# A change to a kernel

A Trainium2 kernel in Tile for eight cores. Each change is traced through the code before it is run; then its result is given, and at the end why.

## The kernel

This version passes the check below. Lines that stand in the diff are not repeated here, as marked.

~~~python
from contextlib import ExitStack
import concourse.bass as bass
import concourse.tile as tile
from concourse import mybir
BF = mybir.dt.bfloat16
F32 = mybir.dt.float32
ACTF = mybir.ActivationFunctionType
ALU = mybir.AluOpType
AX = mybir.AxisListType
EPS = 1e-5
C8 = ("core_a", "core_b", "hbm")
NB = 8
def input_shard_spec():
    return {
        "x": (C8, None, None),
        "adj": (C8, None, None),
        "L1_gnn_conv2_w": ("core_a", "core_b", None),
        "L1_gnn_w_ih": ("hbm", ("core_a", "core_b")),
    }
def kernel(tc, ins, outs):
    nc = tc.nc
    out = outs[0]
# ... lines 23 to 30 stand in the diff
        ps = ctx.enter_context(tc.tile_pool(name="ps", bufs=8, space=bass.MemoryType.PSUM))
        def bank(dt=F32):
# ... lines 33 to 69 stand in the diff
        voff = {}
        r = 0
        for n in vec_names:
            a = ins[n]
            k = 1
            for s in a.shape:
# ... lines 76 to 118 stand in the diff
        hhT = cst.tile([128, 2, 6, 128], BF, name="hhT")
        def prep_small(w):
            bk = bank(BF)
            for ic in range(2):
                for oc in range(2):
                    nc.tensor.transpose(bk[:, ic * 256 + oc * 128: ic * 256 + oc * 128 + 128],
                                        wnat[:, w, oc, ic * 128:ic * 128 + 128], ident[:])
            nc.scalar.copy(wT[:, w].rearrange("p a b -> p (a b)"), bk[:, 0:512])
        def prep_gru():
            bk = bank(BF)
            for j in range(3):
                nc.tensor.transpose(bk[:, j * 128:j * 128 + 128], ihnat[:, j], ident[:])
            nc.scalar.copy(gmine[:].rearrange("p k o -> p (k o)"), bk[:, 0:384])
        def prep_hh():
            for c in range(2):
                bk = bank(BF)
# ... lines 135 to 151 stand in the diff
        def gw(k, gi, oc):
            j = gi * 2 + oc
            if k >= 4:
                return hhT[:, k - 4, j]
            return gall[:, 2 * k + j // 3, (j % 3) * 128:(j % 3) * 128 + 128]
        vc = cst.tile([128, 64], F32, name="vc")
        vd = cst.tile([128, 32], F32, name="vd")
        wse = cst.tile([128, 2, 3], BF, name="wse")
        BN1S, BN1B, BN2B, BR, BZ, BNI, BNH = 0, 2, 6, 8, 10, 12, 14
        def prep_vec():
            def V(n, i=0, k=2):
                o = voff["L1_gnn_" + n] + i
                return vc[:, o:o + k]
            bk = bank(BF)
            nc.tensor.transpose(bk[:, 0:64], vrow[:], ident[0:64, 0:64])
            nc.vector.tensor_copy(vc[:], bk[:, 0:64])
            nc.vector.tensor_copy(wse[:].rearrange("p c s -> p s c"), V("w_se", 0, 6).rearrange("p (s c) -> p s c", c=2))
# ... lines 169 to 196 stand in the diff
                    for t in range(2):
# ... lines 198 to 223 stand in the diff
                    og = pg[:, fc * 256:fc * 256 + 256]
                    lw = [u[:, 2 * i + mc, fc * 128:fc * 128 + 128] for mc in range(2)]
                    nc.tensor.matmul(og, lw[0], ats[p][:, i, 0], start=True, stop=False)
                    nc.tensor.matmul(og[:, 0:128], lw[0], ident[:], start=False, stop=False)
# ... lines 228 to 262 stand in the diff
        HW = 274
        hps = [cst.tile([128, 2, 2, HW], BF, name=f"hp{i}") for i in range(2)]
        Fs = [cst.tile([128, 4, 128], BF, name=f"F{i}") for i in range(2)]
        TAs = [cst.tile([128, 512], BF, name=f"TA{i}") for i in range(2)]
# ... lines 267 to 273 stand in the diff
                gp.memset(TAs[i][:], 0.0)
                gp.memset(TBs[i][:], 0.0)
        st4 = {}
        def conv1(p):
            hT, hp = hTs[p], hps[p % 2]
            for oc in range(2):
                b1 = bank()
                for ic in range(2):
                    nc.tensor.matmul(b1[:], wT[:, 1, ic, oc * 128:oc * 128 + 128], hT[:, ic].rearrange("p b t n -> p (b t n)"),
                                     start=(ic == 0), stop=(ic == 1))
                for b in range(2):
# ... lines 285 to 290 stand in the diff
            nc.vector.tensor_sub(Tv[0], hpv[:, :, 0:272], hpv[:, :, 2:274])
# ... lines 292 to 317 stand in the diff
            sq = wk.tile([128, 4, 1], F32, name="sq")
            nc.vector.tensor_copy(s[:], pss[:, 0:12].rearrange("p (j k) -> p j k", k=3))
            g = gp
            g.tensor_copy(Fp[:, :, 0:3], s[:])
            g.tensor_copy(Fp[:, :, 3:6], s[:])
            g.tensor_tensor(Fp[:, :, 6:9], s[:], Fp[:, :, 0:3], op=ALU.subtract)
            g.tensor_tensor(sq3[:], s[:], s[:], op=ALU.mult)
            g.tensor_tensor(sq[:], sq3[:, :, 0:1], sq3[:, :, 1:2], op=ALU.add)
            g.tensor_tensor(sq[:], sq[:], sq3[:, :, 2:3], op=ALU.add)
            g.tensor_copy(Fp[:, :, 9:10], sq[:])
            g.tensor_tensor(Fp[:, :, 10:11], sq[:], Fp[:, :, 9:10], op=ALU.subtract)
            g.tensor_tensor(Fp[:, :, 64:67], Fp[:, :, 0:3], Fp[:, :, 0:3], op=ALU.add)
# ... lines 330 to 345 stand in the diff
                    nc.tensor.matmul(pd[:, mt * 256:mt * 256 + 256], TA[:, i * 256 + mt * 128:i * 256 + mt * 128 + 128],
                                     TB[:, i * 256:i * 256 + 256], start=True, stop=True)
                A = wk.tile([128, 2, 256], BF, name="A")
                nc.scalar.activation(A[:].rearrange("p a b -> p (a b)"), pd[:], ACTF.Exp)
# ... lines 350 to 355 stand in the diff
                    for mt in range(2):
                        nc.tensor.matmul(pn[:, i * 256:i * 256 + 256], msg[:, 2 * i + mt, dc * 128:dc * 128 + 128], As[i][:, mt],
                                         start=(mt == 0), stop=(mt == 1))
                nc.scalar.copy(xn[:, dc], pn[:])
        def conv2(p):
            hT, T = hTs[p], st4[p, "T"]
            src = [(T[0], 0), (T[1], 0), (T[2], 0), (T[0], 1)]
# ... lines 363 to 372 stand in the diff
                            tt, off = src[k]
                            o0 = 3 * g + off
                            rhs = tt[:, ic, :, o0:o0 + 255:2]
                            nc.tensor.matmul(dst[k], c2w(g, k, ic, oc), rhs, start=first, stop=(k in (1, 2) and g == 5 and ic == 1))
# ... lines 377 to 461 stand in the diff
~~~

## The check

Each version is built for the chip and then run in the instruction-level simulator with its race detector on. The run must end, and the outputs must be finite and agree with the reference within bounds. A version can fail by a data race, a semaphore race, a deadlock, NaN or inf, wrong values, a read of memory that it has not written, or a refusal by the build. The simulator fills memory that was never written with NaN and refuses most reads of bytes that still belong to an earlier tile. Tile gives a tile its slot at its first write; tiles of one tag take their slots in the order in which the code first writes them, while other ready work may be reordered; a deadlock over slots is found when the kernel is built.

## Change 1, to the kernel above

~~~diff
--- before.py
+++ after.py
@@ -23,8 +23,10 @@
     x_d, adj_d = ins["x"], ins["adj"]
     groups = [list(range(8))]
     gp = nc.gpsimd
-    quad = gp.partition_id() // 4
-    half = nc.vector.partition_id() % 2
+    half = nc.scalar.partition_id() % 2
+    vq = nc.vector.partition_id()
+    vhalf = vq % 2
+    vquad = vq // 4
     with ExitStack() as ctx:
         cst = ctx.enter_context(tc.tile_pool(name="cst", bufs=1))
         wk = ctx.enter_context(tc.tile_pool(name="wk", bufs=2))
@@ -33,37 +35,47 @@
             n = 512 if dt == F32 else 1024
             return ps.tile([128, n], dt, name="bk", tag="bk")
         CW = 128 * 17
-        c2nat = cst.tile([128, 2 * CW], BF, name="c2nat")
-        nc.sync.dma_start(out=c2nat[:, 0:CW], in_=ins["L1_gnn_conv2_w"].rearrange("o i k -> o (i k)"))
+        c2nat = cst.tile([128, CW], BF, name="c2nat")
         x = cst.tile([128, NB, 2, 256], BF, name="x")
         adj = cst.tile([128, NB, 2, 256], BF, name="adj")
         wnat = cst.tile([128, 3, 2, 256], BF, name="wnat")
-        def load_pair(p):
-            sl = slice(2 * p, 2 * p + 2)
-            nc.scalar.dma_start(out=adj[:, sl].rearrange("p b t m -> p b (t m)"), in_=adj_d[sl].rearrange("b (p t) m -> p b (t m)", p=128))
-            nc.sync.dma_start(out=x[:, sl].rearrange("p b t m -> p b (t m)"), in_=x_d[sl].rearrange("b (p t) m -> p b (t m)", p=128))
-        load_pair(0)
-        bnown = cst.tile([128, 2], BF, name="bnown")
-        gp.dma_start(out=bnown[:, 0:1], in_=ins["L1_gnn_bn2_g"][bass.ds(quad * 128, 128)].unsqueeze(1))
-        gp.dma_start(out=bnown[:, 1:2], in_=ins["L1_gnn_bn2_v"][bass.ds(quad * 128, 128)].unsqueeze(1))
-        nc.scalar.dma_start(out=wnat[:, 0], in_=ins["L0_gnn_W"].rearrange("(t p) f -> p t f", p=128))
-        brow = cst.tile([1, 515], BF, name="brow")
-        nc.sync.dma_start(out=brow[:, 0:256], in_=ins["L0_gnn_b"][:].unsqueeze(0))
-        load_pair(1)
+        bnall = cst.tile([128, 2, 2], BF, name="bnall")
+        brow = cst.tile([128, 515], BF, name="brow")
         ihnat = cst.tile([128, 3, 128], BF, name="ihnat")
         hhnat = cst.tile([128, 6, 256], BF, name="hhnat")
-        nc.sync.dma_start(out=ihnat[:], in_=ins["L1_gnn_w_ih"].rearrange("(j p) i -> p j i", p=128))
+        vrow = cst.tile([64, 128], BF, name="vrow")
+        def load_adj(eng, p):
+            sl = slice(2 * p, 2 * p + 2)
+            eng.dma_start(out=adj[:, sl].rearrange("p b t m -> p b (t m)"), in_=adj_d[sl].rearrange("b (p t) m -> p b (t m)", p=128))
+        def load_x(eng, p):
+            sl = slice(2 * p, 2 * p + 2)
+            eng.dma_start(out=x[:, sl].rearrange("p b t m -> p b (t m)"), in_=x_d[sl].rearrange("b (p t) m -> p b (t m)", p=128))
+        nc.vector.memset(vrow[:], 0.0)
+        nc.vector.memset(brow[:], 0.0)
+        mhalf = cst.tile([128, 8], F32, name="mhalf")
+        nc.vector.memset(mhalf[:], -0.5)
+        sel = cst.tile([128, 2], F32, name="sel")
+        nc.vector.memset(sel[:, 0:1], 1.0)
+        nc.vector.memset(sel[:, 1:2], 0.0)
+        ones = cst.tile([128, 128], BF, name="ones")
+        nc.vector.memset(ones[:], 0.0)
+        nc.vector.memset(ones[0:1, :], 1.0)
         ident = cst.tile([128, 128], BF, name="ident")
         gp.memset(ident[:], 1.0)
         gp.affine_select(out=ident[:], in_=ident[:], compare_op=ALU.is_equal, fill=0.0,
                          base=0, pattern=[[-1, 128]], channel_multiplier=1)
-        ones = cst.tile([1, 128], BF, name="ones")
-        nc.vector.memset(ones[:], 1.0)
-        mhalf = cst.tile([128, 8], F32, name="mhalf")
-        nc.vector.memset(mhalf[:], -0.5)
-        nc.vector.memset(c2nat[:, CW:], 0.0)
-        vrow = cst.tile([64, 128], BF, name="vrow")
-        nc.vector.memset(vrow[:], 0.0)
+        load_adj(nc.scalar, 0)
+        load_x(nc.sync, 0)
+        nc.scalar.dma_start(out=c2nat[:], in_=ins["L1_gnn_conv2_w"].rearrange("o i k -> o (i k)"))
+        nc.sync.dma_start(out=bnall[:, 0], in_=ins["L1_gnn_bn2_g"].rearrange("(c p) -> p c", p=128))
+        nc.sync.dma_start(out=bnall[:, 1], in_=ins["L1_gnn_bn2_v"].rearrange("(c p) -> p c", p=128))
+        nc.sync.dma_start(out=wnat[:, 0], in_=ins["L0_gnn_W"].rearrange("(t p) f -> p t f", p=128))
+        load_adj(nc.scalar, 1)
+        load_x(nc.sync, 1)
+        nc.sync.dma_start(out=ihnat[:], in_=ins["L1_gnn_w_ih"].rearrange("(j p) i -> p j i", p=128))
+        nc.sync.dma_start(out=brow[0:1, 0:256], in_=ins["L0_gnn_b"][:].unsqueeze(0))
+        nc.sync.dma_start(out=wnat[:, 1], in_=ins["L1_gnn_conv1_w"].rearrange("(t p) f o -> p t (f o)", p=128))
+        nc.sync.dma_start(out=wnat[:, 2], in_=ins["L1_gnn_w_msg"].rearrange("(t p) f -> p t f", p=128))
         vec_names = ["L1_gnn_bn1_g", "L1_gnn_bn1_b", "L1_gnn_bn1_m", "L1_gnn_bn1_v",
                      "L1_gnn_bn2_g", "L1_gnn_bn2_b", "L1_gnn_bn2_m", "L1_gnn_bn2_v",
                      "L1_gnn_b_ih", "L1_gnn_b_hh", "L1_gnn_w_se"]
@@ -76,43 +88,47 @@
                 k *= s
             k //= 128
             v = a[:] if len(a.shape) == 1 else a[:, :].flatten()
-            gp.dma_start(out=vrow[r:r + k, :], in_=v.rearrange("(k p) -> k p", p=128))
+            nc.sync.dma_start(out=vrow[r:r + k, :], in_=v.rearrange("(k p) -> k p", p=128))
             voff[n] = r
             r += k
-        gp.dma_start(out=brow[:, 256:512], in_=ins["L1_gnn_b_msg"][:].unsqueeze(0))
-        gp.dma_start(out=brow[:, 512:515], in_=ins["L1_gnn_b_se"][:].unsqueeze(0))
-        nc.sync.dma_start(out=wnat[:, 1], in_=ins["L1_gnn_conv1_w"].rearrange("(t p) f o -> p t (f o)", p=128))
-        nc.sync.dma_start(out=wnat[:, 2], in_=ins["L1_gnn_w_msg"].rearrange("(t p) f -> p t f", p=128))
+        nc.sync.dma_start(out=brow[0:1, 256:512], in_=ins["L1_gnn_b_msg"][:].unsqueeze(0))
+        nc.sync.dma_start(out=brow[0:1, 512:515], in_=ins["L1_gnn_b_se"][:].unsqueeze(0))
         nc.sync.dma_start(out=hhnat[:], in_=ins["L1_gnn_w_hh"].rearrange("(j p) i -> p j i", p=128))
-        load_pair(2)
-        load_pair(3)
+        for p in (2, 3):
+            load_adj(nc.sync, p)
+            load_x(nc.sync, p)
         c2c = cst.tile([128, 9, 128], BF, name="c2c")
         sdiag = cst.tile([128, 128], BF, name="sdiag")
-        nident = cst.tile([128, 128], BF, name="nident")
         GG = cst.tile([128, 3, 3, 128], F32, name="GG")
         e02 = cst.tile([128, 3, 128], F32, name="e02")
         c2mine = cst.tile([128, 3, 4, 128], BF, name="c2mine")
         c2all = cst.tile([128, 8, 12 * 128], BF, name="c2all")
         pw = cst.tile([128, 8], F32, name="pw")
         pwo = cst.tile([128, 8], F32, name="pwo")
-        def c2cols(off):
-            return c2nat[:, bass.ds(off, CW)].rearrange("p (i k) -> p k i", k=17)
-        nc.vector.tensor_copy(c2c[:, 0:8], c2cols(half * 9)[:, 0:8])
-        nc.vector.tensor_copy(c2c[:, 8:9], c2cols(half * (CW - 8) + 8)[:, 0:1])
-        nc.vector.tensor_scalar(pw[:, 4:5], bnown[:, 1:2], EPS, None, op0=ALU.add)
-        gp.tensor_tensor(pwo[:, 4:5], pw[:, 4:5], mhalf[:, 4:5], op=ALU.pow)
-        nc.vector.tensor_mul(pwo[:, 5:6], bnown[:, 0:1], pwo[:, 4:5])
-        nc.vector.tensor_scalar(sdiag[:], ident[:], pwo[:, 5:6], 0.5, op0=ALU.mult, op1=ALU.mult)
-        for g in range(3):
-            bk = bank()
-            for j in range(3):
-                nc.tensor.matmul(bk[:, j * 128:j * 128 + 128], c2c[:, 3 * g + j], sdiag[:], start=True, stop=True)
-            nc.scalar.copy(GG[:, g].rearrange("p k o -> p (k o)"), bk[:, 0:384])
-        nc.vector.tensor_add(e02[:], GG[:, :, 0], GG[:, :, 2])
-        nc.vector.tensor_scalar(c2mine[:, :, 0], GG[:, :, 0], 2.0, None, op0=ALU.mult)
-        nc.vector.tensor_scalar(c2mine[:, :, 3], GG[:, :, 2], -2.0, None, op0=ALU.mult)
-        nc.vector.tensor_add(c2mine[:, :, 1], e02[:], GG[:, :, 1])
-        nc.vector.tensor_sub(c2mine[:, :, 2], e02[:], GG[:, :, 1])
+        c2v = c2nat[:].rearrange("p (i k) -> p k i", k=17)
+        bnown = cst.tile([128, 2], BF, name="bnown")
+        mk = cst.tile([128, 1], F32, name="mk")
+        def prep_c2a():
+            nc.scalar.copy(c2c[:, 0:8], c2v[:, bass.ds(half * 9, 8)])
+            nc.vector.tensor_copy(mk[:], sel[:, bass.ds(vhalf, 1)])
+            nc.vector.tensor_copy(bnown[:], bnall[:, :, bass.ds(vquad, 1)].rearrange("p a b -> p (a b)"))
+            nc.vector.tensor_scalar(pw[:, 4:5], bnown[:, 1:2], EPS, None, op0=ALU.add)
+            gp.tensor_tensor(pwo[:, 4:5], pw[:, 4:5], mhalf[:, 4:5], op=ALU.pow)
+        def prep_c2b():
+            nc.vector.tensor_scalar(c2c[:, 8:9], c2v[:, 8:9], mk[:], None, op0=ALU.mult)
+            nc.vector.tensor_mul(pwo[:, 5:6], bnown[:, 0:1], pwo[:, 4:5])
+            nc.vector.tensor_scalar(sdiag[:], ident[:], pwo[:, 5:6], 0.5, op0=ALU.mult, op1=ALU.mult)
+            for g in range(3):
+                bk = bank()
+                for j in range(3):
+                    nc.tensor.matmul(bk[:, j * 128:j * 128 + 128], c2c[:, 3 * g + j], sdiag[:], start=True, stop=True)
+                nc.scalar.copy(GG[:, g].rearrange("p k o -> p (k o)"), bk[:, 0:384])
+        def prep_c2c():
+            nc.vector.tensor_add(e02[:], GG[:, :, 0], GG[:, :, 2])
+            nc.vector.tensor_scalar(c2mine[:, :, 0], GG[:, :, 0], 2.0, None, op0=ALU.mult)
+            nc.vector.tensor_scalar(c2mine[:, :, 3], GG[:, :, 2], -2.0, None, op0=ALU.mult)
+            nc.vector.tensor_add(c2mine[:, :, 1], e02[:], GG[:, :, 1])
+            nc.vector.tensor_sub(c2mine[:, :, 2], e02[:], GG[:, :, 1])
         wT = cst.tile([128, 3, 2, 256], BF, name="wT")
         gmine = cst.tile([128, 3, 128], BF, name="gmine")
         gall = cst.tile([128, 8, 3 * 128], BF, name="gall")
@@ -135,17 +151,17 @@
                 for j in range(6):
                     nc.tensor.transpose(bk[:, j * 128:j * 128 + 128], hhnat[:, j, c * 128:c * 128 + 128], ident[:])
                 nc.scalar.copy(hhT[:, c].rearrange("p k o -> p (k o)"), bk[:, 0:768])
-        prep_small(0)
-        prep_gru()
         bbc = cst.tile([128, 256], F32, name="bbc")
-        pb = bank()
-        nc.tensor.matmul(pb[:, 0:256], ones[:], brow[:, 0:256], start=True, stop=True)
-        nc.scalar.copy(bbc[:], pb[:, 0:256])
-        with tc.collective(replica_groups=groups, shared_outs=[c2all[:], gall[:]], sems=2) as cc:
-            cc.remote_dma_broadcast_einops(c2all[:], c2mine[:].rearrange("p g k o -> p (g k o)"), remote_sem=cc.sems[0], repeat="R p f -> S p R f")
-            cc.remote_dma_broadcast_einops(gall[:], gmine[:].rearrange("p k o -> p (k o)"), remote_sem=cc.sems[1], repeat="R p f -> S p R f")
-            cc.wait_inc(cc.sems[0], 16, acquire=[c2all[:]])
-            cc.wait_inc(cc.sems[1], 16, acquire=[gall[:]])
+        def prep_bbc():
+            pb = bank()
+            nc.tensor.matmul(pb[:, 0:256], ones[:], brow[:, 0:256], start=True, stop=True)
+            nc.scalar.copy(bbc[:], pb[:, 0:256])
+        def exchange():
+            with tc.collective(replica_groups=groups, shared_outs=[c2all[:], gall[:]], sems=2) as cc:
+                cc.remote_dma_broadcast_einops(c2all[:], c2mine[:].rearrange("p g k o -> p (g k o)"), remote_sem=cc.sems[0], repeat="R p f -> S p R f")
+                cc.remote_dma_broadcast_einops(gall[:], gmine[:].rearrange("p k o -> p (k o)"), remote_sem=cc.sems[1], repeat="R p f -> S p R f")
+                cc.wait_inc(cc.sems[0], 16, acquire=[c2all[:]])
+                cc.wait_inc(cc.sems[1], 16, acquire=[gall[:]])
         def c2w(g, k, ic, oc):
             j = (g % 3) * 4 + k
             return c2all[:, 4 * oc + 2 * ic + g // 3, j * 128:j * 128 + 128]
@@ -169,28 +185,25 @@
             nc.vector.tensor_scalar(pw[:, 0:2], V("bn1_v"), EPS, None, op0=ALU.add)
             nc.vector.tensor_scalar(pw[:, 2:4], V("bn2_v"), EPS, None, op0=ALU.add)
             gp.tensor_tensor(pwo[:, 0:4], pw[:, 0:4], mhalf[:, 0:4], op=ALU.pow)
+            nc.vector.tensor_add(vd[:, 8:12], V("b_ih", 0, 4), V("b_hh", 0, 4))
+            nc.vector.tensor_scalar(vd[:, 8:12], vd[:, 8:12], 0.5, None, op0=ALU.mult)
+            nc.vector.tensor_copy(vd[:, 12:14], V("b_ih", 4))
+            nc.vector.tensor_copy(vd[:, 14:16], V("b_hh", 4))
+        def prep_vec2():
+            def V(n, i=0, k=2):
+                o = voff["L1_gnn_" + n] + i
+                return vc[:, o:o + k]
             nc.vector.tensor_mul(vd[:, 0:2], V("bn1_g"), pwo[:, 0:2])
             nc.vector.tensor_mul(vd[:, 4:6], V("bn2_g"), pwo[:, 2:4])
             nc.vector.tensor_mul(vd[:, 2:4], V("bn1_m"), vd[:, 0:2])
             nc.vector.tensor_mul(vd[:, 6:8], V("bn2_m"), vd[:, 4:6])
             nc.vector.tensor_sub(vd[:, 2:4], V("bn1_b"), vd[:, 2:4])
             nc.vector.tensor_sub(vd[:, 6:8], V("bn2_b"), vd[:, 6:8])
-            nc.vector.tensor_add(vd[:, 8:12], V("b_ih", 0, 4), V("b_hh", 0, 4))
-            nc.vector.tensor_scalar(vd[:, 8:12], vd[:, 8:12], 0.5, None, op0=ALU.mult)
-            nc.vector.tensor_copy(vd[:, 12:14], V("b_ih", 4))
-            nc.vector.tensor_copy(vd[:, 14:16], V("b_hh", 4))
-            nc.vector.tensor_scalar(nident[:], ident[:], -1.0, None, op0=ALU.mult)
         hTs = [cst.tile([128, 2, 2, 2, 128], BF, name=f"hT{p}") for p in range(4)]
         ats = [cst.tile([128, 2, 2, 256], BF, name=f"at{p}") for p in range(4)]
         dscs = [cst.tile([128, 12], F32, name=f"dsc{p}") for p in range(4)]
         us = {}
-        def s0(p):
-            mv = wk.tile([128, 4, 2], F32, name="mv")
-            q = wk.tile([128, 8], F32, name="q")
-            qo = wk.tile([128, 8], F32, name="qo")
-            msk = wk.tile([128, 4], F32, name="msk")
-            dsc = dscs[p]
-            u = us[p] = wk.tile([128, 4, 256], BF, name="u")
+        def s0t(p):
             pa = bank(BF)
             for i in range(2):
                 for mc in range(2):
@@ -198,26 +211,38 @@
                         o = i * 512 + mc * 256 + t * 128
                         nc.tensor.transpose(pa[:, o:o + 128], adj[:, 2 * p + i, t].rearrange("p (m c) -> p c m", c=2)[:, mc], ident[:])
             nc.scalar.copy(ats[p][:].rearrange("p i a b -> p (i a b)"), pa[:])
+        st0 = {}
+        def s0d(p):
+            mv = wk.tile([128, 4, 2], F32, name="mv")
+            q = wk.tile([128, 8], F32, name="q")
+            qo = wk.tile([128, 8], F32, name="qo")
+            msk = wk.tile([128, 4], F32, name="msk")
+            st0[p] = mv, qo, msk
             nc.vector.tensor_reduce(msk[:], adj[:, 2 * p:2 * p + 2].rearrange("p b t m -> p (b t) m"), AX.X, ALU.add)
             nc.vector.tensor_scalar(q[:, 4:8], msk[:], 1.0, 1e-37, op0=ALU.add, op1=ALU.max)
             nc.vector.tensor_scalar(msk[:], msk[:], 1.0, 0.0, op0=ALU.add, op1=ALU.is_gt)
+            gp.tensor_tensor(qo[:, 4:8], q[:, 4:8], mhalf[:, 4:8], op=ALU.pow)
+            sts = []
             for j in range(4):
                 st = wk.tile([128, 6], F32, name="st", bufs=8)
+                sts.append(st)
                 nc.vector.bn_stats(st[:], x[:, 2 * p + j // 2, j % 2])
-                nc.vector.bn_aggr(mv[:, j], st[:])
+            for j in range(4):
+                nc.vector.bn_aggr(mv[:, j], sts[j][:])
             nc.vector.tensor_scalar(q[:, 0:4], mv[:, :, 1], EPS, None, op0=ALU.add)
-            gp.tensor_tensor(qo[:], q[:], mhalf[:], op=ALU.pow)
+            gp.tensor_tensor(qo[:, 0:4], q[:, 0:4], mhalf[:, 0:4], op=ALU.pow)
+        def s0u(p):
+            mv, qo, msk = st0[p]
+            dsc = dscs[p]
+            u = us[p] = wk.tile([128, 4, 256], BF, name="u")
             nc.vector.tensor_mul(dsc[:, 0:4], qo[:, 4:8], msk[:])
             nc.vector.tensor_mul(dsc[:, 4:8], dsc[:, 0:4], qo[:, 0:4])
             nc.vector.scalar_tensor_tensor(dsc[:, 8:12], mv[:, :, 0], -1.0, dsc[:, 4:8], op0=ALU.mult, op1=ALU.mult)
             for j in range(4):
                 nc.scalar.activation(u[:, j], x[:, 2 * p + j // 2, j % 2], ACTF.Relu, bias=dsc[:, 8 + j:9 + j], scale=dsc[:, 4 + j:5 + j])
         mv2s = {}
-        def s2(p):
-            dsc, u = dscs[p], us[p]
-            mv2 = wk.tile([128, 4, 2], F32, name="mv2")
-            mv2s[p] = mv2
-            ags, pys = [], []
+        def s2a(p):
+            u = us[p]
             for i in range(2):
                 pg = bank()
                 for fc in range(2):
@@ -228,35 +253,48 @@
                     nc.tensor.matmul(og[:, 128:256], lw[1], ident[:], start=False, stop=False)
                     nc.tensor.matmul(og, lw[1], ats[p][:, i, 1], start=False, stop=True)
                 ag = wk.tile([128, 2, 256], BF, name="ag")
+                st0[p, "ag", i] = ag
                 nc.scalar.copy(ag[:].rearrange("p a b -> p (a b)"), pg[:])
-                ags.append(ag)
+        def s2y(p):
+            dsc = dscs[p]
+            mv2 = wk.tile([128, 4, 2], F32, name="mv2")
+            mv2s[p] = mv2
+            r2 = wk.tile([128, 4], F32, name="r2")
+            st0[p, "r2"] = r2
+            q2 = wk.tile([128, 4], F32, name="q2")
             for i in range(2):
                 b = 2 * p + i
                 py = bank()
                 w = wk.tile([128, 2, 256], BF, name="w")
+                ag = st0[p, "ag", i]
                 for t in range(2):
                     o = py[:, t * 256:t * 256 + 256]
                     for fc in range(2):
-                        nc.tensor.matmul(o, ags[i][:, fc, t * 128:t * 128 + 128], wT[:, 0, fc], start=(fc == 0), stop=(fc == 1))
+                        nc.tensor.matmul(o, ag[:, fc, t * 128:t * 128 + 128], wT[:, 0, fc], start=(fc == 0), stop=(fc == 1))
                 for t in range(2):
                     o = py[:, t * 256:t * 256 + 256]
                     nc.vector.scalar_tensor_tensor(w[:, t], o, dsc[:, 2 * i + t:2 * i + t + 1], bbc[:], op0=ALU.mult, op1=ALU.add)
                 nc.vector.scalar_tensor_tensor(x[:, b].rearrange("p t d -> p (t d)"), w[:].rearrange("p t d -> p (t d)"), 0.0,
                                                x[:, b].rearrange("p t d -> p (t d)"), op0=ALU.max, op1=ALU.add)
+                sts = []
                 for t in range(2):
                     st = wk.tile([128, 6], F32, name="st", bufs=8)
+                    sts.append(st)
                     nc.vector.bn_stats(st[:], x[:, b, t])
-                    nc.vector.bn_aggr(mv2[:, 2 * i + t], st[:])
-        def s3(p):
-            mv2 = mv2s[p]
-            q2 = wk.tile([128, 4], F32, name="q2")
-            r2 = wk.tile([128, 4], F32, name="r2")
-            nc.vector.tensor_scalar(q2[:], mv2[:, :, 1], EPS, None, op0=ALU.add)
-            gp.tensor_tensor(r2[:], q2[:], mhalf[:, 0:4], op=ALU.pow)
+                for t in range(2):
+                    nc.vector.bn_aggr(mv2[:, 2 * i + t], sts[t][:])
+                nc.vector.tensor_scalar(q2[:, 2 * i:2 * i + 2], mv2[:, 2 * i:2 * i + 2, 1], EPS, None, op0=ALU.add)
+                gp.tensor_tensor(r2[:, 2 * i:2 * i + 2], q2[:, 2 * i:2 * i + 2], mhalf[:, 0:2], op=ALU.pow)
+        def s3u(p):
+            mv2, r2 = mv2s[p], st0[p, "r2"]
+            for j in range(4):
+                u2 = wk.tile([128, 256], BF, name="u2", bufs=4)
+                st0[p, "u2", j] = u2
+                nc.vector.tensor_scalar(u2[:], x[:, 2 * p + j // 2, j % 2], mv2[:, j, 0:1], r2[:, j:j + 1], op0=ALU.subtract, op1=ALU.mult)
+        def s3t(p):
             pt = bank(BF)
             for j in range(4):
-                u2 = wk.tile([128, 256], BF, name="u2", bufs=4)
-                nc.vector.tensor_scalar(u2[:], x[:, 2 * p + j // 2, j % 2], mv2[:, j, 0:1], r2[:, j:j + 1], op0=ALU.subtract, op1=ALU.mult)
+                u2 = st0[p, "u2", j]
                 for dc in range(2):
                     nc.tensor.transpose(pt[:, dc * 512 + j * 128: dc * 512 + j * 128 + 128], u2[:, dc * 128:dc * 128 + 128], ident[:])
             nc.scalar.activation(hTs[p][:].rearrange("p a b t n -> p (a b t n)"), pt[:], ACTF.Relu)
@@ -267,7 +305,8 @@
         TBs = [cst.tile([128, 512], BF, name=f"TB{i}") for i in range(2)]
         def prep_l1():
             for i in range(2):
-                gp.memset(hps[i][:], 0.0)
+                gp.memset(hps[i][:, :, :, 0:8], 0.0)
+                gp.memset(hps[i][:, :, :, 264:HW], 0.0)
                 gp.memset(Fs[i][:], 0.0)
                 gp.memset(Fs[i][:, :, 11:13], 1.0)
                 gp.memset(Fs[i][:, :, 64 + 9:64 + 11], -1.0)
@@ -285,6 +324,8 @@
                     nc.scalar.activation(hp[:, oc, b, 8:264].rearrange("p (n t) -> p t n", t=2),
                                          b1[:, b * 256:b * 256 + 256].rearrange("p (t n) -> p t n", t=2), ACTF.Relu,
                                          bias=vd[:, BN1B + oc:BN1B + oc + 1], scale=vd[:, BN1S + oc:BN1S + oc + 1])
+        def c1T(p):
+            hp = hps[p % 2]
             T = [wk.tile([128, 2, 2, 272], BF, name=f"T{k}") for k in range(3)]
             hpv = hp[:].rearrange("p c b n -> p (c b) n")
             Tv = [t[:].rearrange("p c b n -> p (c b) n") for t in T]
@@ -292,26 +333,16 @@
             nc.vector.tensor_add(Tv[1], hpv[:, :, 1:273], hpv[:, :, 2:274])
             gp.tensor_tensor(Tv[2], hpv[:, :, 2:274], hpv[:, :, 1:273], op=ALU.subtract)
             st4[p, "T"] = T
-        def msgs(p):
+        def m_s(p):
             hT = hTs[p]
             def tok(dc, j):
                 return hT[:, dc, j // 2, j % 2]
-            msg = wk.tile([128, 4, 256], BF, name="msg")
-            st4[p, "msg"] = msg
             pss = bank()
             for j in range(4):
                 o = pss[:, j * 3:j * 3 + 3]
                 for dc in range(2):
                     nc.tensor.matmul(o, tok(dc, j), wse[:, dc], start=(dc == 0), stop=False)
                 nc.tensor.matmul(o, ones[:], brow[:, 512:515], start=False, stop=True)
-            for i in range(2):
-                pm = bank()
-                for t in range(2):
-                    o = pm[:, t * 256:t * 256 + 256]
-                    for dc in range(2):
-                        nc.tensor.matmul(o, tok(dc, 2 * i + t), wT[:, 2, dc], start=(dc == 0), stop=False)
-                    nc.tensor.matmul(o, ones[:], brow[:, 256:512], start=False, stop=True)
-                nc.scalar.activation(msg[:, 2 * i:2 * i + 2].rearrange("p a b -> p (a b)"), pm[:], ACTF.Relu)
             Fp, TA, TB = Fs[p % 2], TAs[p % 2], TBs[p % 2]
             s = wk.tile([128, 4, 3], F32, name="s")
             sq3 = wk.tile([128, 4, 3], F32, name="sq3")
@@ -330,16 +361,30 @@
             g.tensor_tensor(Fp[:, :, 67:70], Fp[:, :, 6:9], Fp[:, :, 6:9], op=ALU.add)
             g.tensor_tensor(Fp[:, :, 70:73], Fp[:, :, 0:3], Fp[:, :, 0:3], op=ALU.add)
             g.tensor_scalar(Fp[:, :, 75:77], Fp[:, :, 9:11], -1.0, 1.0, op0=ALU.mult, op1=ALU.mult)
+        def m_m(p):
+            hT = hTs[p]
+            def tok(dc, j):
+                return hT[:, dc, j // 2, j % 2]
+            msg = wk.tile([128, 4, 256], BF, name="msg")
+            st4[p, "msg"] = msg
+            for i in range(2):
+                pm = bank()
+                for t in range(2):
+                    o = pm[:, t * 256:t * 256 + 256]
+                    for dc in range(2):
+                        nc.tensor.matmul(o, tok(dc, 2 * i + t), wT[:, 2, dc], start=(dc == 0), stop=False)
+                    nc.tensor.matmul(o, ones[:], brow[:, 256:512], start=False, stop=True)
+                nc.scalar.activation(msg[:, 2 * i:2 * i + 2].rearrange("p a b -> p (a b)"), pm[:], ACTF.Relu)
+        def m_t(p):
+            Fp, TA, TB = Fs[p % 2], TAs[p % 2], TBs[p % 2]
             pf = bank(BF)
             for j in range(4):
                 nc.tensor.transpose(pf[:, j * 128:j * 128 + 128], Fp[:, j], ident[:])
             nc.vector.tensor_copy(TA[0:64, :], pf[0:64, 0:512])
             nc.vector.tensor_copy(TB[0:64, :], pf[64:128, 0:512])
-        def nmp(p):
-            TA, TB, msg = TAs[p % 2], TBs[p % 2], st4[p, "msg"]
-            xn = wk.tile([128, 2, 512], BF, name="xn")
-            st4[p, "xn"] = xn
-            As = []
+        def nd(p):
+            TA, TB = TAs[p % 2], TBs[p % 2]
+            As = st4[p, "A"] = []
             for i in range(2):
                 pd = bank()
                 for mt in range(2):
@@ -350,6 +395,10 @@
                 nc.vector.tensor_mul(A[:].rearrange("p a b -> p (a b)"), A[:].rearrange("p a b -> p (a b)"),
                                      ats[p][:, i].rearrange("p a b -> p (a b)"))
                 As.append(A)
+        def nx(p):
+            msg, As = st4[p, "msg"], st4[p, "A"]
+            xn = wk.tile([128, 2, 512], BF, name="xn")
+            st4[p, "xn"] = xn
             for dc in range(2):
                 pn = bank()
                 for i in range(2):
@@ -363,10 +412,11 @@
             xc = wk.tile([128, 2, 2, 2, 128], BF, name="xc")
             st4[p, "xc"] = xc
             for oc in range(2):
-                M, E = bank(), bank()
+                M = bank()
+                E = bank()
                 Ev = E[:].rearrange("p (b t n) -> p t b n", b=2, t=2)
                 dst = [Ev[:, 0], M[:, 0:256].rearrange("p (b n) -> p b n", b=2), M[:, 256:512].rearrange("p (b n) -> p b n", b=2), Ev[:, 1]]
-                for k in (1, 2, 0, 3):
+                def plane(k):
                     first = True
                     for g in range(6):
                         for ic in range(2):
@@ -377,85 +427,141 @@
                             first = False
                     if k in (0, 3):
                         nc.tensor.matmul(dst[k], ident[:], hT[:, oc, :, k // 3], start=False, stop=True)
+                plane(1)
+                plane(2)
                 S1 = wk.tile([128, 256], F32, name="S1")
                 ab = wk.tile([128, 2, 2, 128], F32, name="ab")
                 nc.scalar.activation(S1[:], M[:, 0:256], ACTF.Identity, bias=vd[:, BN2B + oc:BN2B + oc + 1])
                 S1v = S1[:].rearrange("p (b n) -> p b n", b=2)
                 nc.vector.tensor_add(ab[:, :, 0], dst[2], S1v)
                 nc.vector.tensor_sub(ab[:, :, 1], S1v, dst[2])
+                yield
+                plane(0)
+                plane(3)
                 y = xc[:, oc].rearrange("p b t n -> p (b t n)")
                 nc.vector.tensor_add(y, E[:], ab[:].rearrange("p b t n -> p (b t n)"))
                 nc.vector.tensor_scalar(y, y, 0.0, None, op0=ALU.max)
-        def gates(p):
+                yield
+        def gates(p, lo=0, hi=512):
             hT, xn, xc = hTs[p], st4[p, "xn"], st4[p, "xc"]
-            f = wk.tile([128, 2, 4, 128], BF, name="f")
-            fl = lambda a: a.rearrange("p b t n -> p (b t n)")
-            rhs = [xn[:, 0], xn[:, 1], fl(xc[:, 0]), fl(xc[:, 1]), fl(hT[:, 0]), fl(hT[:, 1])]
+            if lo == 0:
+                st4[p, "f"] = wk.tile([128, 2, 512], BF, name="f")
+            f = st4[p, "f"]
+            n = hi - lo
+            fl = lambda a: a.rearrange("p b t n -> p (b t n)")[:, lo:hi]
+            rhs = [xn[:, 0, lo:hi], xn[:, 1, lo:hi], fl(xc[:, 0]), fl(xc[:, 1]), fl(hT[:, 0]), fl(hT[:, 1])]
             kix = [2, 3, 0, 1, 4, 5]
             for oc in range(2):
                 def gate(gi, ks):
                     bk = bank()
-                    for n, k in enumerate(ks):
-                        nc.tensor.matmul(bk[:], gw(kix[k], gi, oc), rhs[k], start=(n == 0), stop=(n == len(ks) - 1))
-                    return bk
+                    for m, k in enumerate(ks):
+                        nc.tensor.matmul(bk[:, 0:n], gw(kix[k], gi, oc), rhs[k], start=(m == 0), stop=(m == len(ks) - 1))
+                    return bk[:, 0:n]
+                rt = wk.tile([128, 512], BF, name="rt")[:, 0:n]
+                zt = wk.tile([128, 512], BF, name="zt")[:, 0:n]
+                nt = wk.tile([128, 512], BF, name="nt")[:, 0:n]
+                t1 = wk.tile([128, 512], F32, name="t1")[:, 0:n]
+                d1 = wk.tile([128, 512], BF, name="d1")[:, 0:n]
+                ph = gate(2, [4, 5])
                 pr = gate(0, [4, 5, 0, 1, 2, 3])
-                ph = gate(2, [4, 5])
+                nc.scalar.activation(rt, pr, ACTF.Tanh, bias=vd[:, BR + oc:BR + oc + 1], scale=0.5)
+                nc.vector.tensor_scalar(rt, rt, 0.5, 0.5, op0=ALU.mult, op1=ALU.add)
+                nc.vector.scalar_tensor_tensor(t1, ph, vd[:, BNH + oc:BNH + oc + 1], rt, op0=ALU.add, op1=ALU.mult)
+                yield
                 pi = gate(2, [0, 1, 2, 3])
+                nc.vector.tensor_add(t1, pi, t1)
+                nc.scalar.activation(nt, t1, ACTF.Tanh, bias=vd[:, BNI + oc:BNI + oc + 1])
+                yield
                 pz = gate(1, [4, 5, 0, 1, 2, 3])
-                rt = wk.tile([128, 512], BF, name="rt")
-                zt = wk.tile([128, 512], BF, name="zt")
-                nt = wk.tile([128, 512], BF, name="nt")
-                t1 = wk.tile([128, 512], F32, name="t1")
-                d1 = wk.tile([128, 512], BF, name="d1")
-                nc.scalar.activation(rt[:], pr[:], ACTF.Tanh, bias=vd[:, BR + oc:BR + oc + 1], scale=0.5)
-                nc.vector.tensor_scalar(rt[:], rt[:], 0.5, 0.5, op0=ALU.mult, op1=ALU.add)
-                nc.vector.scalar_tensor_tensor(t1[:], ph[:], vd[:, BNH + oc:BNH + oc + 1], rt[:], op0=ALU.add, op1=ALU.mult)
-                nc.vector.tensor_add(t1[:], pi[:], t1[:])
-                nc.scalar.activation(nt[:], t1[:], ACTF.Tanh, bias=vd[:, BNI + oc:BNI + oc + 1])
-                nc.scalar.activation(zt[:], pz[:], ACTF.Tanh, bias=vd[:, BZ + oc:BZ + oc + 1], scale=0.5)
-                nc.vector.tensor_scalar(zt[:], zt[:], 0.5, 0.5, op0=ALU.mult, op1=ALU.add)
-                nc.vector.tensor_sub(d1[:], fl(hT[:, oc]), nt[:])
-                nc.vector.tensor_mul(d1[:], d1[:], zt[:])
-                nc.vector.tensor_add(f[:, oc].rearrange("p j n -> p (j n)"), nt[:], d1[:])
-            every = wk.tile([128, 2, 8, 512], BF, name="every")
-            with tc.collective(replica_groups=groups, shared_outs=[every[:]], sems=2) as cc:
-                for i in range(2):
-                    b = 2 * p + i
-                    po = bank(BF)
-                    om = wk.tile([128, 2, 256], BF, name="om", bufs=3)
-                    for t in range(2):
-                        for dc in range(2):
-                            nc.tensor.transpose(po[:, t * 256 + dc * 128:t * 256 + dc * 128 + 128], f[:, dc, 2 * i + t], ident[:])
-                    nc.vector.tensor_add(om[:].rearrange("p t d -> p (t d)"), po[:, 0:512], x[:, b].rearrange("p t d -> p (t d)"))
-                    cc.remote_dma_broadcast_einops(every[:, i], om[:].rearrange("p t d -> p (t d)"), remote_sem=cc.sems[i],
-                                                   repeat="R p f -> S p R f")
-                    cc.wait_inc(cc.sems[i], 16, acquire=[every[:, i]])
-            for i in range(2):
-                nc.sync.dma_start(out=outv[2 * p + i], in_=every[:, i])
+                nc.scalar.activation(zt, pz, ACTF.Tanh, bias=vd[:, BZ + oc:BZ + oc + 1], scale=0.5)
+                nc.vector.tensor_sub(d1, fl(hT[:, oc]), nt)
+                nc.vector.tensor_scalar(zt, zt, 0.5, 0.5, op0=ALU.mult, op1=ALU.add)
+                nc.vector.tensor_mul(d1, d1, zt)
+                nc.vector.tensor_add(f[:, oc, lo:hi], nt, d1)
+                yield
         outv = out.rearrange("(r i) (p t) d -> i p r (t d)", r=8, p=128)
-        s0(0)
-        s0(1)
-        s2(0)
-        prep_small(1)
-        prep_small(2)
-        prep_vec()
-        prep_l1()
-        s3(0)
-        conv1(0)
-        s0(2)
-        s2(1)
-        msgs(0)
-        s3(1)
-        prep_hh()
-        s0(3)
-        nmp(0)
-        for p in range(4):
-            conv2(p)
-            if p + 1 < 4:
-                conv1(p + 1)
-                msgs(p + 1)
-                nmp(p + 1)
-            if p + 2 < 4:
-                s2(p + 2)
-                s3(p + 2)
-            gates(p)
+        def outp(p, i):
+            b = 2 * p + i
+            f = st4[p, "f"]
+            po = bank(BF)
+            om = wk.tile([128, 2, 256], BF, name="om")
+            every = wk.tile([128, 8, 512], BF, name="every", bufs=4)
+            for t in range(2):
+                for dc in range(2):
+                    o = (2 * i + t) * 128
+                    nc.tensor.transpose(po[:, t * 256 + dc * 128:t * 256 + dc * 128 + 128], f[:, dc, o:o + 128], ident[:])
+            nc.vector.tensor_add(om[:].rearrange("p t d -> p (t d)"), po[:, 0:512], x[:, b].rearrange("p t d -> p (t d)"))
+            with tc.collective(replica_groups=groups, shared_outs=[every[:]], sems=1) as cc:
+                cc.remote_dma_broadcast_einops(every[:], om[:].rearrange("p t d -> p (t d)"), remote_sem=cc.sems[0],
+                                               repeat="R p f -> S p R f")
+                cc.wait_inc(cc.sems[0], 16, acquire=[every[:]])
+            nc.sync.dma_start(out=outv[b], in_=every[:])
+        ET = mybir.EngineType
+        with tc.manual_schedule(engines={ET.PE, ET.DVE, ET.Activation}):
+            s0t(0)
+            prep_c2a()
+            s0d(0)
+            prep_c2b()
+            prep_c2c()
+            s0u(0)
+            prep_small(0)
+            prep_gru()
+            exchange()
+            s2a(0)
+            prep_bbc()
+            s2y(0)
+            prep_l1()
+            s0t(1)
+            prep_small(1)
+            s3u(0)
+            s3t(0)
+            prep_vec()
+            s0d(1)
+            prep_vec2()
+            conv1(0)
+            c1T(0)
+            prep_small(2)
+            m_s(0)
+            m_m(0)
+            s0u(1)
+            prep_hh()
+            for p in range(4):
+                q = p + 1
+                def steps():
+                    nxt = q < 4
+                    nn = q + 1 < 4
+                    if p == 0:
+                        yield lambda: (m_t(0), s2a(1))
+                        yield lambda: (nd(0), s2y(1))
+                        yield lambda: (nx(0), s0t(2), s0d(2))
+                        yield lambda: (s3u(1), s3t(1))
+                    elif nxt:
+                        yield lambda: (outp(p - 1, 0), s2a(q))
+                        yield lambda: (outp(p - 1, 1), s2y(q))
+                        yield lambda: (s0t(q + 1), s0d(q + 1)) if nn else None
+                        yield lambda: (s3u(q), s3t(q))
+                    else:
+                        yield lambda: outp(p - 1, 0)
+                        yield lambda: outp(p - 1, 1)
+                        yield lambda: None
+                        yield lambda: None
+                    if nxt:
+                        yield lambda: (conv1(q), m_s(q))
+                        yield lambda: (c1T(q), m_m(q))
+                        yield lambda: s0u(q + 1) if nn else None
+                        yield lambda: m_t(q)
+                        yield lambda: nd(q)
+                        yield lambda: nx(q)
+                st = steps()
+                for _ in conv2(p):
+                    next(st)()
+                if p < 3:
+                    for _ in gates(p):
+                        next(st)()
+                else:
+                    for _ in gates(p, 0, 256):
+                        pass
+                    for k, _ in enumerate(gates(p, 256, 512)):
+                        if k == 1:
+                            outp(p, 0)
+                    outp(p, 1)
~~~

### Trace

1. Hunks in order.
 - Ids: `quad` goes; `half` moves to the scalar engine; `vhalf`, `vquad` are new on the vector engine.
 - Loads: `c2nat` shrinks to `CW`; `bnall` is new; `brow` and `ones` grow to 128 partitions; `sel` is new; the queues of the DMAs change.
 - conv2 prep: split into `prep_c2a/b/c`, with new `mk`; `nident` goes.
 - `prep_bbc` and `exchange` become functions.
 - `prep_vec2` is split off; `s0`, `s2`, `s3` become `s0t/s0d/s0u`, `s2a/s2y`, `s3u/s3t`.
 - `hps` memset covers only the edges; `c1T` is split from `conv1`; `msgs`/`nmp` become `m_s/m_m/m_t`, `nd/nx`.
 - `conv2` and `gates` become generators; `outp` carries one collective per batch item; `om` goes from 3 to 2 slots, `every` becomes 4 slots of [128,8,512].
 - The order is fixed by `manual_schedule` for PE, DVE and Activation.

2. Tap selection. `c2v[:, bass.ds(half * 9, 8)]` reads taps 0..7 for half 0 and 9..16 for half 1; the last index is 16 of 17. Tap 8 is `c2v[:, 8:9]` times `mk`, where `mk` is `sel[:, bass.ds(vhalf, 1)]`, that is 1.0 or 0.0. The old code read zero padding for half 1 in that place. The values agree, and `c2c[:, 0:9]` is fully written before `prep_c2b` multiplies it. Each register is used on its own engine.

3. `bnall[:, 0]` is loaded as "(c p) -> p c", so column c holds channels 128c..128c+127. `vquad` is 0 or 1 for ids 0..7. `bnown[:, 0:1]` is then gamma and `bnown[:, 1:2]` the variance, as before. The source has a last-dim step of 128 elements; the Trainium skill's DMA page says such a dim lowers to one descriptor per element, which is slow but legal. The copy uses `rearrange("p a b -> p (a b)")` with b of size 1 and a of step 2; the elements are well defined. Whether the builder merges around a size-1 dim is not shown by any printed line.

4. Is anything unwritten in the K=128 bias matmul? `brow` is zeroed whole, then row 0 receives 0:256, 256:512 and 512:515. `ones` is zero except row 0. The product is the bias row, and no NaN enters. The memsets and the DMAs touch the same tile, so Tile orders them. The moved loads on `nc.sync` must not cast; `L0_gnn_b`, `x` and most of the weights were already loaded to BF from that queue, and `L0_gnn_W` from `nc.scalar`. The dtypes of the other vectors are not printed.

5. Edges of `hp`: the memsets cover 0:8 and 264:274, and `conv1` writes 8:264. Together that is all 274 columns for both c and b. `c1T` reads up to 274, and conv2's largest `o0` is 16, reaching column 270 of 272. Covered.

6. Stage splits. In `s0d`, `q[:, 4:8]` is taken from `msk` before `msk` is overwritten. The two pow calls fill `qo` 4:8 and 0:4. In `s2y`, `q2` and `r2` are filled for columns 0:2 and 2:4, and `s3u` reads all four. `vd` 0:8 is written in `prep_vec2`, before `conv1(0)`; 8:16 in `prep_vec`. `bbc` is written in `prep_bbc`, before `s2y(0)`. `wT` 0, 1 and 2 precede `s2y(0)`, `conv1(0)` and `m_m(0)`. `hhT` precedes the loop.

7. Loop trips. For p=0, conv2 yields four times: `m_t(0), s2a(1)`; `nd(0), s2y(1)`; `nx(0), s0t(2), s0d(2)`; `s3u(1), s3t(1)`. Gates yields six: `conv1(1), m_s(1)`; `c1T(1), m_m(1)`; `s0u(2)`; `m_t(1)`; `nd(1)`; `nx(1)`. Ten steps meet ten `next` calls. `xn` of 0 is written in step 3, before gates(0). For p=1, `outp(0, 0)` and `outp(0, 1)` read the finished `f`; `s2a(2)` has `u` and `ats` from trip 0. For p=2, `s2a(3)` uses `s0u(3)` and `s0t(3)` from trip 1, and the `nn` steps give None. For p=3, four steps meet conv2's four yields. The lambdas run at once, so `p` and `q` are current.

8. Could slots deadlock, with three engines held to code order? It is enough that a tile has its last access in code before the first write of the tile `bufs` later.
 - `ag`: two from `s2a(p)`, both read by `s2y(p)` before `s2a(p+1)`.
 - `u2`: four from `s3u`, read by the next call, `s3t`.
 - `u`: `s0u(2)` follows `s2a(1)`.
 - `mv`, `qo`, `msk`: `s0d(2)` follows `s0u(0)`.
 - `A`: two from `nd`, read by `nx` before the next `nd`.
 - `T0..T2`: `c1T(q)` comes after conv2(p) has ended.
 - `f`: read by `outp(p)` in trip p+1; two slots hold it.
 - `rt`, `zt`, `nt`, `t1`, `d1`: two slots, done within one oc.
 No tag needs one more slot than it has.

9. PSUM: `M` and `E` are both made at the top of each oc, but `E` is first written by `plane(0)`, after the yield, and takes its slot there. At every yield each written bank already has its readers issued: `M` by `S1` and `ab`, `E` by `y`, `ph` and `pr` by `t1` and `rt`. The largest live count is far below eight, so step 8's conclusion extends to banks.

10. Accumulation: can a start clear another open group? `plane(1)` stops before `plane(2)` starts in `M`; plane 0 ends with its ident matmul before plane 3 starts in `E`. The Trainium skill's PSUM page says a first matmul clears only bits, not data, so finished columns survive. In `gates` every group has its own bank.

11. Last trip: gates(3, 0, 256) makes `f` and fills columns 0:256; the second pass takes `st4[p, "f"]`. At k == 1, `outp(3, 0)` reads offsets 0 and 128 only; `outp(3, 1)` reads 256 and 384 after the pass ends. `xn`, `xc` and `hT` are sliced with the same (b t n) order.

12. Collectives: each `outp` sends `om` to `every` with `cc.sems[0]` and waits for 16, as each item did on its own semaphore before. Ten semaphores are declared in all, as earlier. `every` is freed by its output DMA, and the fifth use follows the first in code on every core. `exchange` follows `prep_c2c` and `prep_gru`, its two sources. The ready handshake is built by `tc.collective`; its body is not printed.

13. Space: `c2nat` loses 4352 bytes, `nident` goes, `om` loses 1024, and `every` stays at 32768. The additions are small.

14. Weighing: no ordering, slot or value fault was found. The riskiest new access is the `bnown` copy with its size-1 merge and dynamic column; `bnall` written for both columns and `vquad` limited to 0 or 1 close it as to values, leaving only a builder refusal as residue. The version is expected to pass.

Verdict before the run: it passes the check (chance of passing: 77 in 100).

### Result

The version passed the check.

## Why change 1 passed

A near version read memory that it had not written, or went out of bounds:

~~~text
concourse.bass_interp.WorkerFailure: Worker process crashed during simulation: 1 (exit code 1), 2 (exit code 1), 3 (exit code 1), 7 (exit code 1), 8 (exit code 1)
Worker 1 raised RuntimeError: Attempt to read data for sbuf tensor hp0_189 (id: 49) accessed memory that's partially uninitialized
(The other workers' errors are in this exception's `raised`, and on stderr.)
~~~

From that version to this one:

~~~diff
--- before.py
+++ after.py
@@ -511,4 +511,5 @@
             prep_bbc()
             s2y(0)
+            prep_l1()
             s0t(1)
             prep_small(1)
@@ -521,5 +522,4 @@
             c1T(0)
             prep_small(2)
-            prep_l1()
             m_s(0)
             m_m(0)
~~~

The easiest break is the edge columns of `hps[0]`. `conv1(0)` fills only `hp[:, oc, b, 8:264]`, while `c1T(0)` reads `hpv[:, :, 0:272]` and `hpv[:, :, 2:274]`, so columns 0:8 and 264:274 need another writer. The only one is `prep_l1`: `gp.memset(hps[i][:, :, :, 0:8], 0.0)` and `gp.memset(hps[i][:, :, :, 264:HW], 0.0)`. Tile takes dependencies from the order in which the code issues accesses, so a memset written after the read cannot supply it.

In this version `prep_l1()` follows `s2y(0)` and precedes `conv1(0)` and `c1T(0)`. The near version called it after `c1T(0)` and `prep_small(2)`. Its message, a read of `hp0_189` that is "partially uninitialized", fits that: the middle 256 columns were written and the edges were not. The message names no instruction, but only `c1T` reads `hps`, and in the near version `prep_l1()` stood before every call of it except `c1T(0)`, so the reader is one of `c1T(0)`'s operations. The rule that decides, that a read of unwritten memory is refused, is the check's.

The earlier kernel cleared all of `hps[i]`, also inside `prep_l1()`, which it called before `s3(0)` and `conv1(0)`. The call's position protected it.

On a chip. No chip run of this version is shown, and a pass in the simulator leaves that open.

The trace in hindsight. Step 5 came nearest: its 274 columns, largest `o0` of 16 and last column 270 recount correctly. It shows coverage, not order: nothing in it places `prep_l1()` before `c1T(0)`, the one thing the near version got wrong with the same memsets. Step 6 did that ordering check for `vd`, `bbc`, `wT` and `hhT`, but not for `hps`. Step 14 ranked the `bnown` copy as riskiest instead. The pass settles that the builder accepts that copy (step 3), that the unprinted dtypes suit the sync loads (step 4), and that the unprinted handshake body of `tc.collective` (step 12) works in this check.

To carry over. When a setup routine that pads a buffer is called at a new place in a reordered schedule, check that its call stands in the code before the first read of the padding, as well as that the written ranges add up to the whole buffer.
